# A change to a kernel

A Trainium2 kernel in raw Bass. Each change is traced through the code before it is run; then its result is given, and at the end why.

## The inputs

From the reference program:

~~~python
kernel_name = 'mk_gnn_resnorm_d1_gnn_r32_838e1e'
_drawn_inputs = setup_inputs
def setup_inputs(seed: int=0):
    np.random.seed(seed)
    _w = jnp.asarray
    def _rec_inputs():
        import jax
        import jax.numpy as jnp
        _gk = jax.random.key(seed)
        x = -0.0008691 + 1 * jax.random.normal(jax.random.fold_in(_gk, 1), (50000, 128), jnp.float32)
        src = jax.random.randint(jax.random.fold_in(_gk, 2), (25000,), 0, 50000, jnp.int32)
        dst = jnp.minimum((50000 * jax.random.uniform(jax.random.fold_in(_gk, 3), (25000,)) ** 2.0).astype(jnp.int32), 49999)
        _o = jnp.argsort(dst, stable=True)
        src = src[_o]
        dst = dst[_o]
        edge_attr_16 = -0.000191324 + 0.999809 * jax.random.normal(jax.random.fold_in(_gk, 11), (25000, 16), jnp.float32)
        return (x, src, dst, edge_attr_16)
    x, src, dst, edge_attr_16 = _rec_inputs()
    def _L0_gnn_setup():
        import jax, jax.numpy as jnp
        import numpy as np
        N_NODES = 10000
        N_EDGES = 10000
        IN_CH = 128
        LAYER = 128
        EDGE_DIM = 16
        def _edge_conv(x, src, dst, edge_attr, W, b, denom):
            msg = jnp.concatenate([x[src], edge_attr], axis=1) @ W + b
            s = jax.ops.segment_sum(msg, dst, num_segments=x.shape[0])
            return s / denom[:, None]
        key = jax.random.key(seed)
        ks = jax.random.split(key, 12)
        def w(k, shp):
            fan_in = shp[0]
            return jax.random.normal(k, shp, dtype=jnp.float32) / jnp.sqrt(jnp.float32(fan_in))
        return {'x': jax.random.normal(ks[0], (N_NODES, IN_CH), dtype=jnp.float32), 'edge_attr': jax.random.normal(ks[1], (N_EDGES, EDGE_DIM), dtype=jnp.float32), 'edge_index': jax.random.randint(ks[2], (2, N_EDGES), 0, N_NODES, dtype=jnp.int32), 'W0': w(ks[3], (IN_CH + EDGE_DIM, LAYER)), 'b0': jnp.zeros((LAYER,), jnp.float32), 'W1': w(ks[4], (LAYER + EDGE_DIM, LAYER)), 'b1': jnp.zeros((LAYER,), jnp.float32), 'W2': w(ks[5], (2 * LAYER + EDGE_DIM, LAYER)), 'b2': jnp.zeros((LAYER,), jnp.float32), 'W3': w(ks[6], (3 * LAYER + EDGE_DIM, LAYER)), 'b3': jnp.zeros((LAYER,), jnp.float32)}
    _L0_gnn_all = _L0_gnn_setup()
    _L0_gnn_in = {k: v for k, v in _L0_gnn_all.items() if k in ('W0', 'b0', 'W1', 'b1', 'W2', 'b2', 'W3', 'b3')}
    del _L0_gnn_all
    return {'x': x, 'src': src, 'dst': dst, 'edge_attr_16': edge_attr_16, 'L0_gnn_W0': _L0_gnn_in['W0'], 'L0_gnn_b0': _L0_gnn_in['b0'], 'L0_gnn_W1': _L0_gnn_in['W1'], 'L0_gnn_b1': _L0_gnn_in['b1'], 'L0_gnn_W2': _L0_gnn_in['W2'], 'L0_gnn_b2': _L0_gnn_in['b2'], 'L0_gnn_W3': _L0_gnn_in['W3'], 'L0_gnn_b3': _L0_gnn_in['b3']}
def setup_inputs(seed=0):
    import zlib
    import numpy as np
    out = dict(_drawn_inputs(seed))
    spreads = {'L0_gnn_b0': (0.0, 0.415),
     'L0_gnn_b1': (0.0, 0.477),
     'L0_gnn_b2': (0.0, 0.525),
     'L0_gnn_b3': (0.0, 0.1)}
    factors = {}
    for name, (base, spread) in spreads.items():
        noise = np.random.default_rng([zlib.crc32(name.encode()), seed]).standard_normal(out[name].shape)
        drawn = base * np.exp(spread * noise) if base else spread * noise
        out[name] = jnp.asarray(drawn.astype(out[name].dtype))
    for name, factor in factors.items():
        out[name] = (out[name] * factor).astype(out[name].dtype)
    return out
~~~

## The kernel

This version passes the check below. Parts that the changes do not touch are left out, as marked.

~~~python
import concourse.bass as bass
from concourse import mybir
from concourse.alu_op_type import AluOpType as ALU
from contextlib import ExitStack
P = 128
N, D, E, DE = 50000, 128, 25000, 16
T = (E + P - 1) // P
HALF = 7
BODY = 2 * HALF
IT = T // BODY
CT = 200
CG = 4
CW = CG * P
CIT = CT // (2 * CG)
NSEG = CT * P
WIN = 512
HI = (N + P - 1) // P
EW = DE + 4
EP = 3 * DE + 4
ES64 = 64
UNITS = T // HALF
EQ = 4
NQ = UNITS // EQ
WORDS = 49
FRONT, LAST = 4, 3
BLOCKS = ((0, 0), (0, 1), (0, 2), (1, 0), (1, 1), (2, 0))
EK = DE + 1
ES = len(BLOCKS) * EK
LR = 13
LCH = N // (P * LR)
LREST = N - LCH * LR * P
RING = 3
ZRING = 2
RUNITS = (0, 60, 66, 70, 76, 90, 110, 130, 160, CT)
LUNITS = (0, 20, 40, 50, 60, 70, 80, 110, 150, T)
NU = len(RUNITS) - 1
GS = 12
GN, GPK = CT // 2, 6
RB4 = 4
OHG = 6
W1 = D + 1
LROUND = (None, 8, 8, 8)
LSTAGE = (None, 4, 2)
def spread_chunks(n, places):
    return [(2 * i + 1) * places // (2 * n) for i in range(n)]
LPLACE = [None] + [spread_chunks(n, RUNITS[1] // 2) for n in LROUND[1:]]
SPLACE = [None] + [spread_chunks(n, LUNITS[1] // 2) for n in LSTAGE[1:]]
LNR = LROUND[1]
# ... lines 49 to 54 stand in the diff
LOOK_UNIT, EDGE_UNIT = 6, 13
SPAN = LR * P
ZROWS = 16
NZ = 2 * IT * P * ZROWS
PADROW = N + 176
SCH = T * P // 4
EARLY = 8
EPS = 1e-5
f32, bf16, f16 = mybir.dt.float32, mybir.dt.bfloat16, mybir.dt.float16
i32, u32 = mybir.dt.int32, mybir.dt.uint32
ACT = mybir.ActivationFunctionType
AX = mybir.AxisListType
def nested(e, count, u, end, body):
    if u < end:
        with e.If(count > u):
            body(u)
            nested(e, count, u + 1, end, body)
class Chain:
    def __init__(self, eng, sem):
        self.eng, self.sem, self.base, self.n = eng, sem, 0, 0
    def __call__(self, ins):
        self.n += 1
        ins.then_inc(self.sem, 1)
        self.eng.wait_ge(self.sem, self.base + self.n)
    def begin(self, ins):
        self.n += 1
        ins.then_inc(self.sem, 1)
    def sync(self):
        self.eng.wait_ge(self.sem, self.base + self.n)
    def loop(self, i, per):
        self.start, self.per = self.base + self.n, per
        self.base, self.n = i * per + self.start, 0
    def end(self, count):
        assert self.n == self.per, self.n
        self.base, self.n = count * self.per + self.start, 0
def gnn_kernel(nc, x, dst_t, prev_t, src_t, dst_rows, ea, wt, wr, vt, v3, part_of_block, unit_table, out):
    H = nc.dram_tensor("h_rows", [NSEG + 1, W1], f32).ap()
    TT = nc.dram_tensor("part_rows", [NSEG + 1, 4 * D], f32).ap()
    TT4 = TT.rearrange("r (f c) -> (r f) c", c=D)
    PL = nc.dram_tensor("listed_parts", [T * P, 2 * D], f32).ap()
    ZF = nc.dram_tensor("z_of_nodes", [NZ, D], f32).ap()
    SEA = nc.dram_tensor("sorted_features", [T * P, DE], f32).ap()
    SLD = nc.dram_tensor("src_low_rows", [T, P], f16).ap()
    SDT, SPT, SST = (nc.dram_tensor(f"sorted_{n}_t", [P * (T + 1), 1], i32).ap() for n in ("dst", "prev", "src"))
    with ExitStack() as ctx:
        sb = lambda n, s, d: ctx.enter_context(nc.sbuf_tensor(n, s, d))
        pb = lambda n: ctx.enter_context(nc.psum_tensor(n, [P, 512], f32))
        sem = lambda n: ctx.enter_context(nc.semaphore(n))
        UT = sb("UT", [P, NSEG], f32)
# ... lines 104 to 106 left out
        OH = ECS_[:, 0:OHG * 4 * P].rearrange("p (g j w) -> p g j w", g=OHG, j=2)
        G = sb("G", [P, BODY, W1 + 1], f32)
        SX = sb("SX", [P, 6 * 4 * D], f32)
        S = SX[:, 0:BODY * P].rearrange("p (j w) -> p j w", w=P)
# ... lines 111 to 113 left out
        LROWS = SX[:, 0:2 * LB * D].rearrange("p (b j c) -> p b j c", b=2, c=D)
        US = SX[:, BODY * P:BODY * P + 2 * CW]
        ET = sb("ET", [P, 2, CW], bf16)
        FAR = US[:, 0:HALF * P].rearrange("p (j w) -> p j w", w=P)
# ... lines 118 to 143 left out
        ut_ = sb("unit_table", [P, 5 * NU], f32)
# ... lines 145 to 168 left out
        shift = sb("shift", [P, RING, LR], f32)
        dev = sb("dev", [P, RING, 4, LR], f32)
        stat = sb("stat", [P, RING, LR, 6], f32)
        sd = sb("sd", [P, RING, LR], f32)
        rs = sb("rs", [P, RING, LR], f32)
# ... lines 174 to 177 left out
        first_blocks, second_bits = c0r[:, 0:CT // 2], c0r[:, CT // 2:CT]
# ... lines 179 to 203 left out
        SA = carve([BODY, 2 * P], bf16, 2)
        EF_START = at[0]
        EF = carve([2, EQ * HALF, DE], f32, 4)
        EB = carve([2, EQ * HALF, EP], bf16, 2)
        WEP = EF.rearrange("p b j w -> p (b j w)")[:, 0:6 * D].bitcast(bf16).rearrange("p (c w) -> p c w", w=4 * D)
        EB_END = at[0]
        LA = carve([2, HALF, P], f16, 2)
        OHW = carve([2, HALF, WORDS + 1], f16, 2)
        WI = carve([5, WORDS], i32, 4)
        WF = carve([3, WORDS], f32, 4)
        TAB = carve([2, WORDS], f16, 2)
        JUNK = LA.rearrange("p b j w -> p (b j w)")[:, 0:BODY * 2 * WORDS].rearrange("p (j w) -> p j w", w=2 * WORDS)
# ... lines 216 to 218 left out
        OS = carve([2, HALF * P], f16, 2)
# ... lines 220 to 225 left out
        ECS = carve([2 * CG, len(BLOCKS), EK], bf16, 2)
# ... lines 227 to 232 left out
        PARTS = slice(1, 4 * D + 1)
        at[0] = 0
        XL = carve([RING, LR * D], f32, 4)
        ZL = carve([ZRING, LR * D], f32, 4)
# ... lines 237 to 248 left out
        DB = UT[:, 0:T * P]
        SG = [pb("segp0"), pb("segp1")]
        LP = [pb("lp0"), pb("lp1")]
        TP, XB = pb("tp"), pb("xb")
        HP = [pb("hp0"), pb("hp1")]
        PBANK = HP + SG
        LPB = [h[:, :].bitcast(bf16) for h in LP]
        names = (
# ... lines 257 to 264 left out
            "ln_stat ln_sd shift_ready act_normed rest_in rest_done rest_out link_ln").split()
# ... lines 266 to 269 left out
        ones_built, group_summed, first_added, rest_copied = ([None] + [sem(f"{n}{k}") for k in (1, 2, 3)] for n in ("ones_built", "group_summed", "first_added", "rest_copied"))
# ... lines 271 to 278 left out
        ld_xz, st_o = ([sem(f"{n}{q}") for q in range(RING)] for n in ("ld_xz", "st_o"))
# ... lines 280 to 284 left out
        ut_rows = lambda q, w: UT[:, 2 * q * w:(2 * q + 2) * w].rearrange("p (j w) -> p j w", w=w)[:, :, 0:D]
        plrows = PL.rearrange("(b p) c -> p b c", p=P)
        RBANK = SG + HP
        LN_ROWS = LCH * SPAN
        xv = x[0:LN_ROWS, :].rearrange("(g p r) c -> g p (r c)", p=P, r=LR)
        zv = ZF[0:LN_ROWS, :].rearrange("(g p r) c -> g p (r c)", p=P, r=LR)
        zfill = ZF.rearrange("(g p q r) c -> g p q (r c)", p=P, q=ZROWS // CG, r=CG)
        ov = out[0:LN_ROWS, :].rearrange("(g p r) c -> g p (r c)", p=P, r=LR)
        one = lambda ap, g: ap[bass.ds(g, 1)]
        rows4 = lambda ap: ap.rearrange("o p j c -> (o p) j c")
        tile4 = lambda ap: ap.rearrange("p (j c) -> p j c", c=D)
        within = lambda value, most: nc.s_assert_within(value, 0, most, skip_runtime_bounds_check_because="a block or a row within its window, by the masks and the ranks it is packed from")
        def seg_steps(e):
            e.wait_ge(s["ec_ready"], 1)
            return e.value_load(counts[0:1, 0:1], min_val=1, max_val=CIT)
        def list_counts(e, which):
            e.wait_ge(s["list_ready"], 1)
            return [e.value_load(counts[0:1, c:c + 1], min_val=1, max_val=m) for c, m in which]
        UNITS_R, UNITS_L, GROUPS, PAIRS = (1, NU), (2, NU), (4, CT // 2), (5, T // 2)
        SCATTERS = HALF * 4 * 16
        def unsorted(e):
            e.wait_ge(s["order_known"], 1)
            return e.value_load(counts[0:1, 3:4], min_val=0, max_val=T * P)
        @block.sync
        def _(e):
# ... lines 310 to 335 left out
            e.dma_start(H[0:1, :], ZERO[0:1, 0:W1]).then_inc(s["zrow"], 16)
# ... lines 337 to 342 left out
            def load_features(q):
                b = q % 2
                rows = EF[:, b, :, :].rearrange("p (h j) w -> p h j w", h=EQ)
# ... lines 346 to 348 left out
                with e.If(bad > 0):
                    for h in range(EQ):
                        e.dma_start(rows[:, h, :, :], sea[q][:, h, :, :]).then_inc(ld_ea[b], 4 * (16 // EQ))
                with e.If(bad < 1):
                    for h in range(EQ):
                        e.dma_start(rows[:, h, :, :], eaq[q][:, h, :, :]).then_inc(ld_ea[b], 4 * (16 // EQ))
# ... lines 355 to 371 left out
            n_fill = e.value_load(counts[0:1, 0:1], min_val=1, max_val=CIT)
            for i in range(CIT):
                with e.If(n_fill <= i):
                    for b in (0, 1):
# ... lines 376 to 378 left out
                        e.dma_start(hrows[g], ZERO[:, 0:W1].unsqueeze(1).to_broadcast([P, CG, W1])).then_inc(s["zfill"], 16)
# ... lines 380 to 382 left out
            def store_products(i, b):
# ... lines 384 to 387 left out
                e.dma_start(rows4(one(hrows, g)), HS3[:, b, :, 0:W1]).then_inc(st_p[b], 16)
                e.dma_start(rows4(one(trows, g)), HS3[:, b, :, W1:W1 + 4 * D]).then_inc(st_p[b], 16)
# ... lines 390 to 393 left out
            n_e, n_l = list_counts(e, (UNITS_R, UNITS_L))
# ... lines 395 to 405 left out
            def load_chunk(c):
                b = c % RING
                if c >= RING:
                    e.wait_ge(st_o[b], 16 * (c // RING))
                e.dma_start(XL[:, b, :], xv[c]).then_inc(ld_xz[b], 16)
# ... lines 411 to 413 left out
            def chunk(c):
                if 1 <= c < LCH - 1:
                    load_chunk(c + 1)
            def round_chunks(k):
                for c in range(LROUND[k]):
                    chunk(LBASE[k] + c)
            def l_pairs(body, tail=None):
                def unit(u):
                    for q in range(LUNITS[u] // 2, LUNITS[u + 1] // 2):
                        body(q)
                    if tail:
                        tail(LUNITS[u + 1] // 2)
                unit(0)
                nested(e, n_l, 1, NU, unit)
            def store_rows(k, q):
                w, part = ((W1, 3), (D, 0))[k - 1]
                e.wait_ge(rows_made[k], q + 1)
                e.dma_start(lrows[:, 2 * q:2 * q + 2, part * D:(part + 1) * D], ut_rows(q, w)).then_inc(s["rows_out"], 16)
            def first_pair(q):
                for i, place in enumerate(SPLACE[1]):
                    if max(place - ADDLAG, 0) == q:
                        chunk(SBASE[1] + i)
# ... lines 436 to 448 left out
            def l_batches(part, here, done):
                def unit(u):
                    lo, hi = LUNITS[u] // LB, (LUNITS[u + 1] + LB - 1) // LB
                    for t in range(lo, hi):
                        done(t, min((t + 1) * LB, T) // 2)
                        if t + 2 < hi:
                            load_batch(t + 2, part, here)
                        for w in range(u + 1, NU):
                            if LUNITS[w] <= (t + 2) * LB < LUNITS[w + 1]:
                                with e.If(n_l > w):
                                    load_batch(t + 2, part, here)
                unit(0)
                nested(e, n_l, 1, NU, unit)
            def second_batch(t, end):
                for q in range(t * LB // 2, end):
                    store_rows(2, q)
                    if q in SPLACE[2]:
                        chunk(SBASE[2] + SPLACE[2].index(q))
# ... lines 467 to 487 left out
        def _(e):
# ... lines 489 to 512 left out
            last_node = e.snap(e.to_reg(N - 1))
            last_row = e.snap(e.to_reg(NSEG))
            last_sum = e.snap(e.to_reg(NZ - 1))
            last_part = e.snap(e.to_reg(4 * NSEG + 3))
            bad = unsorted(e)
            with e.If(bad > 0):
                with e.Fori(0, 2 * IT) as i:
# ... lines 520 to 522 left out
                    for j in range(HALF):
                        for dst_, rows_, w in ((SEA, SEF[:, j, :], 0), (SDT, SPAY[:, 0, j:j + 1], 1),
                                               (SST, SPAY[:, 1, j:j + 1], 1), (SPT, SPAY[:, 0, j:j + 1], 2)):
                            g.indirect_dma_start(dst_, bass.IndirectOffsetOnAxis(ap=SPOS[:, w, j:j + 1], axis=0), rows_, None,
# ... lines 527 to 540 left out
            for u in range(UNITS):
# ... lines 542 to 545 left out
                for j in range(HALF):
                    c = u * HALF + j
                    slot = c % BODY
                    g.indirect_dma_start(G[:, slot, 0:D], None, x, bass.IndirectOffsetOnAxis(ap=srci[:, c:c + 1].bitcast(u32), axis=0),
# ... lines 550 to 554 left out
            def scatter_step(i):
                    for b in (0, 1):
# ... lines 557 to 560 left out
                        for j in range(CG):
                            c = q * CG + j
                            g.indirect_dma_start(ZF, bass.IndirectOffsetOnAxis(ap=sum_rows[:, c:c + 1], axis=0), HS3[:, b, j, 3 * D + 1:4 * D + 1], None,
                                                 bounds_check=last_sum, oob_is_err=False).then_inc(scat[b], 16)
            nested(e, n_s, 0, CIT, scatter_step)
            n_e, n_l, n_q = list_counts(e, (UNITS_R, UNITS_L, PAIRS))
            e.wait_ge(s["zrow"], 32)
            n_z = e.value_load(counts[0:1, 6:7], min_val=0, max_val=CIT)
# ... lines 569 to 573 left out
            def gather_x(q):
# ... lines 575 to 578 left out
                for w in (0, 1):
                    b = 2 * q + w
                    g.indirect_dma_start(G[:, 2 * r + w, 0:D], None, x, bass.IndirectOffsetOnAxis(ap=node_x[:, b:b + 1], axis=0),
                                         bounds_check=last_node, oob_is_err=False).then_inc(x_here[r], 16)
            def round_(k, table, last):
                def unit(u):
                    for n in range(RUNITS[u], RUNITS[u + 1]):
                        if n >= GS:
                            e.wait_ge((first_added if k == 1 else group_summed)[k], (n - GS) // 2 + 1)
                        g.indirect_dma_start(G[:, n % GS, 0:W1 if k == 1 else D], None, table, bass.IndirectOffsetOnAxis(ap=take[k - 1][:, n:n + 1], axis=0),
                                             bounds_check=last, oob_is_err=False).then_inc(row_here[k][n % GS // 2], 16)
                unit(0)
                nested(e, n_e, 1, NU, unit)
            def gather_wide(q):
# ... lines 593 to 596 left out
                for w in (0, 1):
                    b = 2 * q + w
                    g.indirect_dma_start(wide_slot(r)[:, w, :], None, TT, bass.IndirectOffsetOnAxis(ap=wide_row[:, b:b + 1], axis=0),
                                         bounds_check=last_row, oob_is_err=False).then_inc(wide_here[r], 16)
            def l_units(unit):
                own = lambda u: unit(LUNITS[u] // 2, LUNITS[u + 1] // 2)
                own(0)
                nested(e, n_l, 1, NU, own)
            def first_rows(lo, hi):
                for q in range(lo, hi + XLAG):
                    if q < hi:
                        gather_wide(q)
                    if q - XLAG >= lo:
                        gather_x(q - XLAG)
                for q in range(hi - WRING, hi):
                    e.wait_ge(parts_out[q % WRING], 16 * (q // WRING + 1))
                e.sem_inc(s["pool_tick"], 1)
            def last_rows(lo, hi):
                for b in range(2 * lo, 2 * hi):
                    if b % LB == 0:
                        e.wait_ge(s["y_normed"], b // LB + 1)
                    g.indirect_dma_start(out, bass.IndirectOffsetOnAxis(ap=node_u[:, b:b + 1], axis=0), UT[:, b * D:(b + 1) * D], None,
# ... lines 619 to 630 left out
            for b in range(RING):
                e.wait_ge(st_o[b], 16 * (LCH // RING))
# ... lines 633 to 638 left out
        def _(e):
            a = nc.scalar
            win = [e.alloc_register(f"awin{j}") for j in range(BODY)]
# ... lines 642 to 644 left out
            def clear(lo, hi):
                return a.copy(UT[:, lo * CW:hi * CW].rearrange("p (c w) -> p c w", w=CW), ZERO[:, :].unsqueeze(1).to_broadcast([P, hi - lo, CW]))
# ... lines 647 to 651 left out
            a.copy(RB[:, 3 * D:4 * D], TP[:, 0:D]).then_inc(s["weights_in"], 1)
            e.wait_ge(s["weights_mm"], 2)
            a.copy(RB[:, 0:2 * D], HP[0][:, 0:2 * D]).then_inc(s["weights_in"], 1)
            e.wait_ge(s["weights_mm"], 3)
            a.copy(M[:, :], TP[:, 0:3 * D]).then_inc(s["weights_in"], 1)
            e.wait_ge(s["weights_mm"], 4)
            a.copy(WEF[0:ES, 0:3 * D], HP[1][0:ES, 0:3 * D]).then_inc(s["weights_in"], 1)
# ... lines 659 to 661 left out
            a.copy(srct[:, :], HP[0][0:T // 2, 0:2 * P]).then_inc(s["src_copied"], 1)
            def row_ones(u):
                rows = S[:, (u % 2) * HALF:(u % 2 + 1) * HALF, :]
# ... lines 665 to 668 left out
                for j in range(HALF):
                    c = u * HALF + j
                    last = a.activation(FAR[:, j, :], iota[:, 0:P], ACT.Abs, bias=rel[:, c:c + 1], scale=-1.0)
                last.then_inc(s["far"], 1)
                e.wait_ge(s["far"], u + 1)
                for lo, hi in ((0, FRONT), (FRONT, HALF)):
                    a.activation(rows[:, lo:hi, :], FAR[:, lo:hi, :], ACT.Relu, bias=unit1[:, 0:1], scale=-1.0).then_inc(s["row_built"], 1)
            def x_out(u):
                for q, lo in ((0, 0), (1, FRONT)):
                    a.load(win[0:1], s0r[0:1, u * HALF + lo:u * HALF + lo + 1])
                    w = a.snap(win[0], min_val=0, max_val=T * P - 1)
# ... lines 680 to 682 left out
                    first = UT[:, bass.ds(w, 1)]
                    a.activation(first, SG[q][:, 0:1], ACT.Identity, bias=first).then_inc(s["x_summed"], 1)
                    a.copy(UT[:, bass.ds(w + 1, CW - 1)], SG[q][:, 1:CW]).then_inc(s["x_summed"], 1)
                    a.copy(UT[:, bass.ds(w + CW, 1)], ZERO[:, 0:1]).then_inc(s["x_summed"], 1)
            clear_at = [*range(LOOK_UNIT), *range(EDGE_UNIT, EDGE_UNIT + IT - LOOK_UNIT)]
            def clear_sums(u):
                for q in (0, 1):
                    e.dma_start(zfill[2 * clear_at.index(u) + q], ZERO[:, :].unsqueeze(1).to_broadcast([P, ZROWS // CG, CW])).then_inc(s["cleared"], 16)
# ... lines 691 to 698 left out
            def edge_hi(i):
                e.wait_ge(s["et_mm"], i * 2 + 2)
                e.sem_inc(s["act_tick"], 1)
                a.copy(ECS[:, :, 0:3, :], ECv[:, bass.ds(i * 2 * CG, 2 * CG), 0:EK].unsqueeze(2).to_broadcast([P, 2 * CG, 3, EK])).then_inc(s["es_hi"], 1)
            def edge_mid(i):
                e.wait_ge(s["es_rest"], i + 1)
                a.copy(ECS[:, :, 3:5, :], ECR[:, :, :].unsqueeze(2).to_broadcast([P, 2 * CG, 2, EK])).then_inc(s["es_mid"], 1)
            def edge_cols(g):
# ... lines 707 to 709 left out
                    e.wait_ge(s["p_mm"], g * 4 + 4)
                a.copy(ET[0:ES, b, :], LPB[b][0:ES, 0:CW]).then_inc(s["et_copied"], 1)
            edge_hi(0)
            edge_mid(0)
            for g in (0, 1):
                edge_cols(g)
            edge_hi(1)
            edge_mid(1)
            def scale_products(i, b):
                g = i * 2 + b
                e.wait_ge(st_p[b], i * 32 + 32)
                if g >= 2:
                    e.wait_ge(scat[b], 64 * i)
                for j in (2, 3):
                    e.wait_ge(s["p_mm"], g * 4 + (j + 9))
                    a.activation(HS3[:, b, j, PARTS], PBANK[j][:, :], ACT.Identity, bias=zero1[:, 0:1], scale=inv[:, g * CG + j:g * CG + j + 1]).then_inc(s["p_act"], 1)
            def step(i):
                for b in (0, 1):
                    scale_products(i, b)
                    if i + 1 < CIT:
                        edge_cols(i * 2 + b + 2)
                if i + 1 == CIT:
                    e.sem_inc(s["et_copied"], 2)
                if i + 2 < CIT:
                    edge_hi(i + 2)
                    edge_mid(i + 2)
            nested(e, n_s, 0, CIT, step)
            n_e, n_l = list_counts(e, (UNITS_R, UNITS_L))
            def sqrt_rows(c):
                b = c % RING
                e.wait_ge(s["ln_stat"], c + 1)
                a.activation(sd[:, b, :], dev[:, b, 1, :], ACT.Sqrt, bias=eps[:, 0:1]).then_inc(s["ln_sd"], 1)
            def norm_rows(c):
                b = c % RING
                e.wait_ge(s["shift_ready"], c + 1)
                for r in range(LR):
                    k = slice(r * D, (r + 1) * D)
                    last = a.activation(XL[:, b, k], XL[:, b, k], ACT.Identity, bias=shift[:, b, r:r + 1], scale=rs[:, b, r:r + 1])
                last.then_inc(s["act_normed"], 1)
                e.wait_ge(s["act_normed"], c + 1)
                e.dma_start(ov[c], XL[:, b, :]).then_inc(st_o[b], 16)
            def chunk(c):
# ... lines 752 to 763 stand in the diff
                e.wait_ge(s["y_var"], t + 2)
                a.activation(sd_l[:, b, 0:n], dev_l[:, b, 1, 0:n], ACT.Sqrt, bias=eps[:, 0:1]).then_inc(s["y_sd"], 1)
                e.wait_ge(s["y_shift"], t + 1)
                for r in range(n):
                    c = t * LB + r
                    last = a.activation(UT[:, c * D:(c + 1) * D], UT[:, c * D:(c + 1) * D], ACT.Identity, bias=shift_l[:, b, r:r + 1], scale=rs_l[:, b, r:r + 1])
                last.then_inc(s["y_normed"], 1)
            def l_unit(u):
                for lo in range(LUNITS[u], LUNITS[u + 1], LB):
                    batch(lo // LB, min(LB, T - lo))
            l_unit(0)
            nested(e, n_l, 1, NU, l_unit)
        @block.vector
        def _(e):
            v = nc.vector
            link = Chain(e, s["dve"])
            for n, c in (("p_vec", 2),):
                e.sem_inc(s[n], c)
            v.memset(EC, 0.0)
            et = slice(0, T)
            e.wait_ge(s["ld_dst"], 16)
            e.wait_ge(s["ld_prev"], 16)
            link(v.tensor_tensor(flag[:, et], dsti[:, et], previ[:, et], ALU.is_lt))
            e.sem_inc(s["flags_in"], 1)
            e.wait_ge(s["flags_mm"], 1)
            link(v.reduce_sum(cf[:, 6:7], TP[:, et], AX.X))
            link(v.tensor_copy(counts[:, 3:4], cf[:, 6:7]))
            e.sem_inc(s["order_known"], 1)
            bad = unsorted(e)
            with e.If(bad > 0):
                slink = Chain(e, s["sort_dve"])
                e.wait_ge(s["const"], 2)
                e.wait_ge(s["ld_src"], 16)
                e.wait_ge(s["ld_bc"], 32)
                slink(v.tensor_copy(DB, DB.bitcast(i32)))
                slink(v.tensor_copy(nl[:, et], dsti[:, et]))
                slink(v.tensor_scalar(SBELOW, iota[:, 0:P], iotap[:, 0:1], None, ALU.is_lt))
                with e.Fori(0, 2 * IT) as i:
                    slink.loop(i, 22 * HALF)
                    for j in range(HALF):
                        c = bass.ds(i * HALF + j, 1)
                        d = nl[:, c]
                        own = UT[:, bass.ds((i * HALF + j) * P, P)]
# ... lines 807 to 825 left out
                slink(v.memset(UT[:, 0:EARLY * CW], 0.0))
# ... lines 827 to 859 left out
            spread = lambda t, lo, n: units(t)[:, :, lo:lo + 1].to_broadcast([P, UNITS, n])
# ... lines 861 to 873 left out
            def window_places(ranks_, width, block, within_):
                link(v.tensor_copy(within_[:, et], block[:, et]))
                v.tensor_scalar(block[:, et], within_[:, et], float(width), None, ALU.mult)
# ... lines 877 to 894 left out
            crows = [e.alloc_register(f"ewin{j}") for j in range(8)]
# ... lines 896 to 910 left out
            def word_ones(c):
# ... lines 912 to 916 left out
                k = slice(c * HALF, (c + 1) * HALF)
# ... lines 918 to 967 left out
            def select(c):
                e.wait_ge(s["look_mm"], c + 1)
                for j in range(HALF):
                    k = slice(c * HALF + j, c * HALF + j + 1)
                    bank, at_ = (LP, HP)[c % 2][j // FRONT], (j % FRONT) * 2 * WORDS
                    last = v.scalar_tensor_tensor(out=JUNK[:, (c % 2) * HALF + j, :], in0=iota2[:, :, :].rearrange("p q w -> p (q w)"),
                                                  scalar=his[:, k], in1=bank[:, at_:at_ + 2 * WORDS], op0=ALU.is_equal, op1=ALU.mult, accum_out=idx[:, k])
                last.then_inc(s["looked"], 1)
# ... lines 976 to 1020 left out
            def edge_parts(q):
# ... lines 1022 to 1026 left out
                hi_, mid, lo = (EB[:, b, :, w:w + DE] for w in (0, EW, EW + DE))
                c = slice(q * EQ * HALF, (q + 1) * EQ * HALF)
# ... lines 1029 to 1034 left out
                link(v.tensor_tensor(lo, f, mid, ALU.subtract))
                e.sem_inc(s["e_split"], 1)
            def edge_ones(c):
                if c >= 2:
                    e.wait_ge(s["e_mm"], c - 1)
                for j in range(HALF):
                    last = v.tensor_scalar(SA[:, (c % 2) * HALF + j, :], iotah[:, :], rela[:, c * HALF + j:c * HALF + j + 1], None, ALU.is_equal)
                last.then_inc(s["e_built"], 1)
            def edge_add(c):
                v.load(crows[0:1], c0r[0:1, c * HALF:c * HALF + 1])
                at_ = v.snap(crows[0], min_val=0, max_val=(CT - 4) * EW)
                e.wait_ge(s["e_mm"], c + 1)
                to = EC[:, bass.ds(at_, (HALF + 1) * EW)].rearrange("p (k w) -> p k w", w=EW)
# ... lines 1048 to 1052 left out
            def list_build(c):
# ... lines 1054 to 1056 left out
                chunk = slice(c * HALF, (c + 1) * HALF)
                v.tensor_tensor(SA2[:, b, :, :], iotah[:, 0:P].unsqueeze(1).to_broadcast([P, HALF, P]),
                                list_lo[:, chunk].unsqueeze(2).to_broadcast([P, HALF, P]), ALU.is_equal)
                link(v.tensor_tensor(HOT[:, b, :, :], iota[:, 0:HALF + 1].unsqueeze(1).to_broadcast([P, HALF, HALF + 1]),
                                     list_hi[:, chunk].unsqueeze(2).to_broadcast([P, HALF, HALF + 1]), ALU.is_equal))
                v.tensor_tensor(V32[:, b, :, :, :], V4[:, chunk, :].unsqueeze(2).to_broadcast([P, HALF, HALF + 1, 4]),
                                HOT[:, b, :, :].unsqueeze(3).to_broadcast([P, HALF, HALF + 1, 4]), ALU.mult).then_inc(s["a_built"], 1)
            def list_add(c):
                v.load(crows[1:2], list_block[0:1, c * HALF:c * HALF + 1])
                at_ = v.snap(crows[1], min_val=0, max_val=CT * 4)
                e.wait_ge(s["a_mm"], c + 1)
                to = AC[:, bass.ds(at_, (HALF + 1) * 4)]
# ... lines 1069 to 1098 left out
            def list_ranks():
# ... lines 1100 to 1115 left out
                for words, of, n, radix in ((second_bits, wlo, GPK, 2.0), (first_blocks, nodec, GPK // 2, 256.0)):
# ... lines 1117 to 1129 left out
                col = lambda q: ut_[:, q * NU:(q + 1) * NU]
                for at_, starts, sizes, total in ((1, 0, 1, cf[:, 1:2]), (4, 0, 2, cf[:, 1:2]), (2, 3, 1, cf[:, 6:7]), (5, 3, 4, cf[:, 6:7])):
                    link(v.scalar_tensor_tensor(out=wlo[:, 0:NU], in0=col(starts), scalar=total, in1=col(sizes), op0=ALU.is_lt, op1=ALU.mult, accum_out=cf[:, 3:4]))
# ... lines 1133 to 1190 left out
            nested(e, n_s, 3, CIT, step)
            n_e, n_l, n_g, n_q = list_counts(e, (UNITS_R, UNITS_L, GROUPS, PAIRS))
            lnk = Chain(e, s["link_ln"])
            def row_stats(b, rows, cols, src_):
                for r in range(rows):
                    last = v.bn_stats(stat[cols, b, r, :], src_[cols, r * D:(r + 1) * D])
                lnk(last)
                sm, var, df, vs = (dev[cols, b, q, 0:rows] for q in range(4))
                even, odd = stat[cols, b, 0:rows, 1], stat[cols, b, 0:rows, 4]
                v.tensor_tensor(sm, even, odd, ALU.add)
                v.tensor_tensor(vs, stat[cols, b, 0:rows, 2], stat[cols, b, 0:rows, 5], ALU.add)
                lnk(v.tensor_tensor(df, even, odd, ALU.subtract))
                lnk(v.scalar_tensor_tensor(out=df, in0=df, scalar=0.25, in1=df, op0=ALU.mult, op1=ALU.mult))
                return v.scalar_tensor_tensor(out=var, in0=vs, scalar=1.0 / D, in1=df, op0=ALU.mult, op1=ALU.add)
            al = slice(0, P)
            def stats_chunk(c):
                b = c % RING
                e.wait_ge(ld_xz[b], 32 * (c // RING + 1))
                lnk(v.tensor_tensor(XL[:, b, :], XL[:, b, :], ZL[:, c % ZRING, :], ALU.add))
                row_stats(b, LR, al, XL[:, b, :]).then_inc(s["ln_stat"], 1)
            def norm_chunk(c):
                b = c % RING
                e.wait_ge(s["ln_sd"], c + 1)
                lnk(v.reciprocal(rs[:, b, :], sd[:, b, :]))
                v.scalar_tensor_tensor(out=shift[:, b, :], in0=dev[:, b, 0, :], scalar=-0.5, in1=rs[:, b, :], op0=ALU.mult, op1=ALU.mult).then_inc(s["shift_ready"], 1)
            def chunk(c):
                stats_chunk(c)
                if c:
                    norm_chunk(c - 1)
            def build_ones(k, g):
                if g >= OHG:
                    e.wait_ge(group_summed[k], g - OHG + 1)
                if k == 1:
                    j = (2 * g) % GS
                    v.tensor_copy(G[:, j:j + 2, W1], pay[:, 2 * g:2 * g + 2])
                for j in (0, 1):
                    last = v.tensor_scalar(OH[:, g % OHG, j, :], iota[:, :], rel[:, 2 * g + j:2 * g + j + 1], None, ALU.is_equal)
                last.then_inc(ones_built[k], 1)
            def add_first(k, g, word, n):
                width = W1 if k == 1 else D
                bank = RBANK[g % RB4]
                w = within(v.snap((v.snap(word, min_val=0, max_val=2 ** 24 - 1) >> 8 * n & 255) * width), (T - 1) * width)
                e.wait_ge(group_summed[k], g + 1)
                if k == 1:
                    j = (2 * g) % GS
                    v.tensor_copy(l1_of_src[:, 2 * g:2 * g + 2], G[:, j:j + 2, 0])
                if g == 0:
                    v.tensor_copy(UT[:, 0:width], bank[:, 0:width]).then_inc(first_added[k], 1)
                else:
# ... lines 1240 to 1247 stand in the diff
                    for g in range(lo, hi + LAG):
                        if g < hi:
                            build_ones(k, g)
                        o = g - lo - LAG
                        if o >= 0:
                            if o % 3 == 0:
                                v.load(crows[0:1], first_blocks[0:1, lo + o:lo + o + 1])
                            add_first(k, lo + o, crows[0], o % 3)
                        if u == 0 and g < hi and g in LPLACE[k]:
                            chunk(LBASE[k] + LPLACE[k].index(g))
                unit(0)
                nested(e, n_e, 1, NU, unit)
                e.wait_ge(first_added[k], n_g)
                e.wait_ge(rest_copied[k], n_g)
                e.sem_inc(s["tick"], 1)
            def l_units(unit):
                own = lambda u: unit(LUNITS[u] // 2, LUNITS[u + 1] // 2)
                own(0)
                nested(e, n_l, 1, NU, own)
            def add_x(q):
                r = q % WRING
                e.wait_ge(x_here[r], X_BEFORE + 32 * (q // WRING + 1))
                own = wide_slot(r)[:, :, 2 * D:3 * D]
                v.tensor_tensor(own, own, G[:, 2 * r:2 * r + 2, 0:D], ALU.add).then_inc(s["z_added"], 1)
            def first_rows(lo, hi):
                for q in range(lo, hi + ADDLAG):
                    if q < hi:
                        r = q % WRING
                        rows = wide_slot(r)
                        e.wait_ge(wide_here[r], 32 * (q // WRING + 1))
                        v.tensor_copy(node_x[:, 2 * q:2 * q + 2], rows[:, :, 3 * D + 1]).then_inc(s["node_here"], 1)
                        for w in (0, 1):
                            b = 2 * q + w
                            own = UT[:, b * W1:b * W1 + D]
                            v.scalar_tensor_tensor(out=own, in0=own, scalar=rows[:, w, 3 * D:3 * D + 1], in1=rows[:, w, 0:D], op0=ALU.mult, op1=ALU.add)
                        v.tensor_copy(inv_l[:, 2 * q:2 * q + 2], rows[:, :, 3 * D])
                        v.tensor_copy(node_l[:, 2 * q:2 * q + 2], rows[:, :, 3 * D + 1]).then_inc(rows_made[1], 1)
                        if q in SPLACE[1]:
                            chunk(SBASE[1] + SPLACE[1].index(q))
                    if q - ADDLAG >= lo:
                        add_x(q - ADDLAG)
                for q in range(hi - WRING, hi):
                    e.wait_ge(parts_out[q % WRING], 16 * (q // WRING + 1))
                e.sem_inc(s["tick"], 1)
            def second_rows(lo, hi):
                for q in range(lo, hi):
# ... lines 1294 to 1296 left out
                    for w in (0, 1):
                        b = 2 * q + w
                        own = UT[:, b * D:(b + 1) * D]
                        last = v.scalar_tensor_tensor(out=own, in0=own, scalar=inv_l[:, b:b + 1], in1=LROWS[:, t % 2, b % LB, :], op0=ALU.mult, op1=ALU.add)
                    last.then_inc(rows_made[2], 1)
                    if q in SPLACE[2]:
                        chunk(SBASE[2] + SPLACE[2].index(q))
            def stats_batch(t, n):
                b = t % 2
                e.wait_ge(px_in[b], 16 * (t // 2 + 1))
                for r in range(n):
                    o = t * LB + r
                    own = UT[:, o * D:(o + 1) * D]
                    last = v.scalar_tensor_tensor(out=own, in0=own, scalar=inv_l[:, o:o + 1], in1=LROWS[:, b, r, :], op0=ALU.mult, op1=ALU.add)
                last.then_inc(s["z_made"], 1)
                e.wait_ge(s["z_made"], t + 1)
                for r in range(n):
                    o = t * LB + r
                    last = v.bn_stats(stat_l[:, b, r, :], UT[:, o * D:(o + 1) * D])
                lnk(last)
# ... lines 1317 to 1328 left out
            def last_rows(lo, hi):
                ts = [(b // LB, min(LB, T - b)) for b in range(2 * lo, 2 * hi, LB)]
# ... lines 1331 to 1336 left out
            q = slice(0, LREST)
# ... lines 1338 to 1347 left out
            own_col = UT[:, 0:T * W1].rearrange("p (b w) -> p b w", w=W1)[:, :, D]
# ... lines 1349 to 1373 left out
            norm_chunk(LCH - 1)
            l_units(last_rows)
        @block.tensor
        def _(e):
# ... lines 1378 to 1400 left out
            for w in (0, 1):
                last = t.transpose(HP[0][0:T // 2, w * P:(w + 1) * P], src_low[:, w * (T // 2):(w + 1) * (T // 2)], identf)
            last.then_inc(s["src_turned"], 1)
            xwin = [e.alloc_register(f"xwin{j}") for j in range(2)]
            ewin = [e.alloc_register(f"ewin_pe{j}") for j in range(1)]
            def block_start(word, j, step):
# ... lines 1407 to 1409 left out
                return within(t.snap(t.snap(word, min_val=0, max_val=2 ** 27 - 1) >> bits & 7 * step), (HALF - 1) * step)
            def row_start(word, j):
# ... lines 1412 to 1414 left out
                return within(t.snap(t.snap(word, min_val=0, max_val=2 ** 27 - 1) >> bits & 511), (FRONT - 1) * P)
            def x_unit(u):
                t.load(xwin, xpack[0:1, u::UNITS])
                for q, lo, hi in ((0, 0, FRONT), (1, FRONT, HALF)):
# ... lines 1419 to 1421 left out
                    for j in range(lo, hi):
                        slot = (u % 2) * HALF + j
                        w = row_start(xwin[q], j - lo)
                        if j == lo:
# ... lines 1426 to 1428 left out
                        t.matmul(SG[q][:, bass.ds(w, P)], G[:, slot, 0:D], S[:, slot, :], start=False, stop=j == hi - 1).then_inc(s["summed"], 1)
            def edge_chunk(c):
                b, q = c % 2, c // EQ
                t.load(ewin, epack[0:1, c:c + 1])
# ... lines 1433 to 1436 left out
                for j in range(HALF):
                    k = block_start(ewin[0], j, ES64)
                    for w in (0, 1):
                        last = t.matmul(LP[b][:, bass.ds(k + w * ES64, EP)], SA[:, b * HALF + j, w * P:(w + 1) * P],
                                        EB[:, q % 2, (c % EQ) * HALF + j, 0:EP], start=False, stop=j == HALF - 1 and w == 1)
                last.then_inc(s["e_mm"], 1)
            def word_sums(c):
                e.wait_ge(s["oh_built"], c + 1)
                for j in range(HALF):
                    last = t.matmul(TP[:, 0:WORDS], LA[:, c % 2, j, :], OHW[:, c % 2, j, 0:WORDS], start=c + j == 0, stop=c == UNITS - 1 and j == HALF - 1)
                last.then_inc(s["tab_mm"], 1)
            def edge_turn(g):
# ... lines 1449 to 1452 left out
                for j in range(CG):
                    last = t.transpose(LPB[b][0:ES, j * P:(j + 1) * P], ECS[:, b * CG + j, :, :].rearrange("p c w -> p (c w)"), ident[:, :])
                last.then_inc(s["et_mm"], 1)
            def look_up(c):
# ... lines 1457 to 1460 left out
                for j in range(HALF):
                    bank, at_ = (LP, HP)[b][j // FRONT], (j % FRONT) * 2 * WORDS
                    last = t.matmul(bank[:, at_:at_ + 2 * WORDS], OS[:, b, j * P:(j + 1) * P], TAB[:, :, :].rearrange("p q w -> p (q w)"), start=True, stop=True)
                last.then_inc(s["look_mm"], 1)
# ... lines 1465 to 1468 left out
            def list_chunk(c):
# ... lines 1470 to 1473 left out
                for j in range(HALF):
                    last = t.matmul(HP[b][:, 0:(HALF + 1) * 4], SA2[:, b, j, :], V32[:, b, j, :, :].rearrange("p k w -> p (k w)"), start=j == 0, stop=j == HALF - 1)
                last.then_inc(s["a_mm"], 1)
            for u in range(UNITS):
# ... lines 1478 to 1485 left out
                elif u < EDGE_UNIT:
# ... lines 1487 to 1501 left out
            def products(g):
                b = g % 2
                e.wait_ge(s["et_copied"], g + 3)
                for j in range(CG):
                    e.wait_ge(s["p_vec" if j < 2 else "p_act"], g * 2 + (j % 2 + 1))
                    c = slice(j * P, (j + 1) * P)
                    t.matmul(PBANK[j][:, :], ET[:, b, c], WE[:, :], start=True, stop=False)
                    t.matmul(PBANK[j][:, 0:3 * D], UT[:, (g * CG + j) * P:(g * CG + j + 1) * P], M[:, :], start=False, stop=True).then_inc(s["p_mm"], 1)
# ... lines 1510 to 1530 left out
            nested(e, n_s, 2, CIT, step)
            n_e, = list_counts(e, (UNITS_R,))
# ... lines 1533 to 1535 left out
            def sum_group(k, g, off):
                width, first = (W1, 1) if k == 1 else (D, 0)
                bank = RBANK[g % RB4]
                e.wait_ge(ones_built[k], g + 1)
                if g >= RB4:
                    e.wait_ge(first_added[k], g - RB4 + 1)
                    e.wait_ge(rest_copied[k], g - RB4 + 1)
                t.matmul(bank[:, 0:3 * width], ZH[:, 0:P], ZH[:, 0:3 * width], start=True, stop=False)
                e.wait_ge(row_here[k][g % (GS // 2)], 32 * (2 * g // GS + 1))
                for j in (0, 1):
                    slot = (2 * g + j) % GS
                    for w in (0, 1):
                        at_ = w * width if j == 0 else off * width + w * width
                        last = t.matmul(bank[:, bass.ds(at_, width)], OH[:, g % OHG, j, w * P:(w + 1) * P], G[:, slot, first:first + width],
                                        start=False, stop=j == 1 and w == 1)
                last.then_inc(group_summed[k], 1)
            for k in (1, 2, 3):
                def unit(u):
                    lo, hi = RUNITS[u] // 2, RUNITS[u + 1] // 2
                    for g in range(lo, hi):
                        n = (g - lo) % GPK
                        if n == 0:
                            t.load(ewin, second_bits[0:1, g:g + 1])
                        sum_group(k, g, t.snap(t.snap(ewin[0], min_val=0, max_val=2 ** GPK - 1) >> n & 1))
                unit(0)
                nested(e, n_e, 1, NU, unit)
def kernel(x, src, dst, edge_attr_16, L0_gnn_W0, L0_gnn_b0, L0_gnn_W1, L0_gnn_b1, L0_gnn_W2, L0_gnn_b2, L0_gnn_W3, L0_gnn_b3):
# ... lines 1563 to 1583 left out
    run, blk = np.array(RUNITS), np.array(LUNITS)
    starts = lambda a: np.concatenate([[-1], a[1:-1] * P])
    table = np.concatenate([starts(run), np.ones(NU), np.diff(run) // 2, starts(blk), np.diff(blk) // 2])
# ... lines 1587 to 1596 left out
~~~

## The check

Each version is built for the chip and then run in the instruction-level simulator with its race detector on. The run must end, and the outputs must be finite and agree with the reference within bounds. A version can fail by a data race, a semaphore race, a deadlock, NaN or inf, wrong values, a read of memory that it has not written, or a refusal by the build. The simulator fills memory that was never written with NaN and refuses most reads of bytes that still belong to an earlier tile. The race detector takes semaphore waits and drains, with what follows from them, as order. Queue order serves between TensorE's matmuls and transposes, except in the row-tile case below; on another engine it does not order a compute instruction's write after an earlier compute instruction's read, whatever the distance. It also counts as data races, when nothing orders them, two engines on one PSUM bank and 32-partition quadrant, reads included; two matmuls from different row tiles of one tiling mode into one bank and quadrant; and two Pool instructions in which different Q7 cores both read or both write the same 16 partitions, the cores being counted from each operand's start partition. A wait on an engine's compute instruction covers its earlier compute instructions. Most reads of SBUF or PSUM bytes last written under another tensor's name are refused, padding included.

## Change 1, to the kernel above

~~~diff
--- before.py
+++ after.py
@@ -49,6 +49,7 @@
 XLAG = 2
 WRING = 6
 ADDLAG = 3
+LAG = 4
 LBASE = (None, 0, LNR + LSTAGE[1], LNR + LSTAGE[1] + LROUND[2] + LSTAGE[2])
 SBASE = (None, LNR, LNR + LSTAGE[1] + LROUND[2])
 LB = 10
@@ -752,12 +753,56 @@
                 sqrt_rows(c)
                 if c:
                     norm_rows(c - 1)
-            for c in range(LNR):
-                chunk(c)
+            awin = e.alloc_register("rest_blocks")
+            def rest_copy(k, g, o):
+                width = W1 if k == 1 else D
+                if o % 3 == 0:
+                    a.load([awin], first_blocks[0:1, g:g + 1])
+                w = within(a.snap((a.snap(awin, min_val=0, max_val=2 ** 24 - 1) >> 8 * (o % 3) & 255) * width), (T - 1) * width)
+                e.wait_ge(group_summed[k], g + 1)
+                if g:
+                    e.wait_ge(rest_copied[k], g)
+                a.copy(UT[:, bass.ds(w + width, 2 * width)], RBANK[g % RB4][:, width:3 * width]).then_inc(rest_copied[k], 1)
+            def norm_piece(c, lo, hi):
+                b = c % RING
+                if lo == 0:
+                    e.wait_ge(s["shift_ready"], c + 1)
+                for r in range(lo, hi):
+                    q = slice(r * D, (r + 1) * D)
+                    last = a.activation(XL[:, b, q], XL[:, b, q], ACT.Identity, bias=shift[:, b, r:r + 1], scale=rs[:, b, r:r + 1])
+                if hi == LR:
+                    last.then_inc(s["act_normed"], 1)
+                    e.wait_ge(s["act_normed"], c + 1)
+                    e.dma_start(ov[c], XL[:, b, :]).then_inc(st_o[b], 16)
+            def act_round(k):
+                def unit(u):
+                    lo, hi = RUNITS[u] // 2, RUNITS[u + 1] // 2
+                    rows = []
+                    for g in range(lo, hi + LAG):
+                        o = g - lo - LAG
+                        if o >= 0:
+                            rest_copy(k, lo + o, o)
+                        if u == 0 and g in LPLACE[k]:
+                            c = LBASE[k] + LPLACE[k].index(g)
+                            for piece in rows:
+                                norm_piece(*piece)
+                            sqrt_rows(c)
+                            rows = [(c - 1, r, min(r + 4, LR)) for r in range(0, LR, 4)] if c else []
+                        elif rows:
+                            norm_piece(*rows.pop(0))
+                    for piece in rows:
+                        norm_piece(*piece)
+                unit(0)
+                nested(e, n_e, 1, NU, unit)
+            act_round(1)
             e.wait_ge(s["y_var"], 1)
             a.activation(sd_l[0:LREST, 0, 0:1], dev_l[0:LREST, 0, 1, 0:1], ACT.Sqrt, bias=eps[0:LREST, 0:1]).then_inc(s["y_sd"], 1)
-            for c in range(LNR, LCH):
+            for c in range(LNR, LBASE[2]):
                 chunk(c)
+            act_round(2)
+            for c in range(SBASE[2], LBASE[3]):
+                chunk(c)
+            act_round(3)
             norm_rows(LCH - 1)
             def batch(t, n):
                 b = t % 2
@@ -1240,8 +1285,6 @@
                     e.wait_ge(rest_copied[k], g)
                     to = UT[:, bass.ds(w, width)]
                     v.tensor_tensor(to, to, bank[:, 0:width], ALU.add).then_inc(first_added[k], 1)
-                v.tensor_copy(UT[:, bass.ds(w + width, 2 * width)], bank[:, width:3 * width]).then_inc(rest_copied[k], 1)
-            LAG = 4
             def round_(k):
                 def unit(u):
                     lo, hi = RUNITS[u] // 2, RUNITS[u + 1] // 2
~~~

### Trace

1. Hunks in order.
 - Hunk 1 makes `LAG = 4` a module constant.
 - Hunk 2 (scalar engine) replaces the plain loops over `chunk(c)` with `act_round(1..3)`. New `rest_copy` reads `first_blocks` and columns `width:3*width` of `RBANK[g % RB4]`, writes `UT`, and increments `rest_copied[k]`. New `norm_piece` touches `XL`, `shift`, `rs`, `act_normed`, `st_o`.
 - Hunk 3 (vector engine) removes the copy into `UT[w + width ...]` that incremented `rest_copied[k]`, and the local `LAG`.

2. Constants. `LNR` = 8, so `LBASE` = (None, 0, 12, 22) and `SBASE` = (None, 8, 20). `LCH` = 50000 // 1664 = 30. Vector's `build_ones`/`add_first` loop still finds `LAG` = 4 globally. The scalar chunks are 0..7 in `act_round(1)`, 8..11 plain, 12..19 in `act_round(2)`, 20..21 plain, 22..29 in `act_round(3)`, then `norm_rows(29)`. Every chunk is covered once.

3. Are the normalised pieces complete? `LPLACE` spreads 8 chunks over 30 places: 1, 5, 9, 13, 16, 20, 24, 28. At place 5 (c = 1) `rows` becomes (0, 0..4), (0, 4..8), (0, 8..12), (0, 12..13), four pieces. Places 6, 7 and 8 pop three, and the fourth is flushed at place 9 before `sqrt_rows(2)`. From place 13 to 16 only two are popped and the rest is flushed at 16. The loop `for piece in rows: norm_piece(*piece)` at the end of the unit flushes chunk 6. Chunk 7 is normalised by the plain `chunk(8)`. Complete.

4. Can the engines block each other? At place g, vector does `add_first` for o = g - 4, then `stats_chunk(c)` and `norm_chunk(c - 1)`. Scalar does `rest_copy` for the same o, then `sqrt_rows(c)`, which needs `ln_stat` >= c+1 from vector. Of scalar, vector's add at o waits only for `rest_copied` >= o, an earlier copy. `norm_chunk(c - 1)` needs `ln_sd` >= c, given at the previous place. A piece of c - 1 needs `shift_ready` >= c, which vector gives at place g. TensorE needs `first_added` and `rest_copied` >= g-3. Loads of chunk c+1 need the store of c-2, issued before then. No cycle appears.

5. New operands. Width `3 * W1` = 387 fp32, below 512, so the read stays in one bank. ScalarE may read PSUM, and the destination is SBUF fp32. `within` bounds w by (T-1)*width = 195*129 = 25155 and the last column written by 25155+387 = 25542, below `NSEG` = 25600. Legal.

6. Who reads the bank of group g, and what orders them? `sum_group(k, g)` increments `group_summed[k]` to g+1. Vector's `add_first` does `e.wait_ge(group_summed[k], g + 1)` and reads `bank[:, 0:width]`. Scalar's `rest_copy` does `e.wait_ge(group_summed[k], g + 1)`, then, if g, `e.wait_ge(rest_copied[k], g)`, and reads `RBANK[g % RB4][:, width:3 * width]`.
 Group 0, k = 1: both wait for `group_summed[1]` >= 1. Vector runs `v.tensor_copy(UT[:, 0:width], bank[:, 0:width])` from `SG[0]` columns 0..128, and scalar reads `SG[0]` columns 129..386. Neither waits for the other.

7. Does another line order the two reads? Scalar's first chunk wait is at place 1, whereas `rest_copy(1, 0, 0)` is at place 4. At place 4 there is no chunk, so scalar's last wait on vector is from place 1, before vector's `add_first(0)`. In the other direction, vector at g = 0 has no `rest_copied` wait, and at g = 1 it waits for `rest_copied` >= 1, which covers copy 0 but not copy 1. So add g and copy g are open to each other. A middle trip is the same: g = 10, bank `HP[0]`, vector waits for `rest_copied` >= 10, scalar for `rest_copied` >= 10, and copy 10 gives 11. The Trainium skill's PSUM page says that two engines on one bank and quadrant collide even when both read, and in disjoint columns. The check counts this as a data race. The fault holds on every group, in every round.

8. Does the removed copy take an order away on vector itself? Hunk 3's context begins at line 1240, the first line under `else:`: `e.wait_ge(rest_copied[k], g)`. Formerly vector's copy for g-1 raised that count after add g-1, so the wait covered the add. Now scalar raises it, and the branch has no wait on `first_added[k]`. Add g reads and writes `UT[:, bass.ds(w, width)]`, where w may equal that of add g-1 if both groups start in one block. TensorE's wait before group g reaches only `first_added[k]` >= g-3. The accumulations then form an unordered read after write whenever two starts coincide; the VectorE page says its pipeline flush does not make this safe. Whether starts coincide depends on the data and on lines left out.

9. Disjointness in `UT` between engines. Add g writes from w to w+width; copy g+1 writes from w'+width with w' >= w if the starts do not fall, so it does not touch add g's block. Add g+1 at w' may read what copy g wrote, and `rest_copied` >= g+1 orders that. The bank's refill by TensorE waits for both `first_added` and `rest_copied`, so reuse four groups later is closed.

10. Other waits. `act_normed` is raised once per chunk at `hi == LR` and waited for as c+1, unchanged. `first_blocks` is loaded every third group by scalar, with three 8-bit fields as on vector. Scalar waited for `list_ready` in `list_counts` before this. The writers' details are left out, and nothing printed argues against them.

11. Weighing. Progress, chunk coverage and bounds hold. The certain fault is step 7: vector and scalar read one PSUM bank on all partitions with only the common `group_summed[k]` wait, from group 0 of round 1. The vector accumulation of step 8 is a second, data-dependent race of the same class. The expected result is a data race reported as a PSUM bank conflict at the first group.

Verdict before the run: it fails with a data race (chance of passing: 4 in 100).

### Result

The version failed with a data race.

~~~text
PsumBankConflict: PSUM bank conflict (core 0): Activation READ(segp0) and the earlier DVE READ(segp0) both use PSUM bank 0, partitions 0-31, and nothing orders them: the earlier instruction is DVE instruction #1220 and engine Activation is only synchronized with DVE instructions through #1209.
Prior Instruction I-17003 : DVE TensorCopy out=[dt.float32@UT_set:[[25600, 128], [1, 129]]] in=[dt.float32@segp0_set:[[512, 128], [1, 129]]]  update:S[first_added1]++1
Current Instruction I-7507 : ACT TensorCopy out=[dt.float32@UT_set:R[Activation_tmp_7516][[25600, 128], [1, 258]]] in=[dt.float32@segp0_set+129:[[512, 128], [1, 258]]]  update:S[rest_copied1]++1
~~~

## Trying a fix

Steps 6 and 7 found it: DVE instruction #1220 reads `segp0` columns 0..128 and Activation, synchronized only through #1209, reads from 129. `rest_copy` needs a wait for `first_added[k]` at g + 1, which also closes step 8 through `rest_copied`.

~~~diff
--- before.py
+++ after.py
@@ -763,4 +763,5 @@
                 if g:
                     e.wait_ge(rest_copied[k], g)
+                e.wait_ge(first_added[k], g + 1)
                 a.copy(UT[:, bass.ds(w + width, 2 * width)], RBANK[g % RB4][:, width:3 * width]).then_inc(rest_copied[k], 1)
             def norm_piece(c, lo, hi):
~~~

Copy g now follows add g, and add g+1 already waits for copy g, so bank reads and `UT` accesses alternate across the engines. The new risk is a deadlock: scalar at a place needs vector's add of that place, while vector needs scalar only from earlier places, so no cycle closes. Left-out users of `UT`, likely ordered through vector, remain the larger doubt. Chance of passing: 84 in 100.

The patched version passed the check.

The run confirms that `e.wait_ge(first_added[k], g + 1)` orders the two readers and that no deadlock appears; the patched version was not run on a chip. It cures the fault, giving up the overlap of add g with copy g and with the later copies that could run ahead of it. A wait in `add_first` for copy g could part the reads too, but would leave adjacent adds with no chunk between them unordered. The forecast's "likely ordered through vector" guesses at left-out lines.

## Why change 1 failed

The rule comes from the check: two engines on one bank and quadrant need an order, even if both only read. Before the change `add_first` made both reads, so no two reading engines met. A chip can give wrong results: the PSUM page records read against read, also at disjoint columns, as `PSUM_COLLISION` with mostly wrong data when the accesses overlap.

The trace in hindsight. Step 7 decided it, on group 0.

Step 3 is false where it says that the loop `for piece in rows: norm_piece(*piece)` at the end of the unit "flushes chunk 6". In round 1 `rows` is filled at place 28, g runs on to 33, and the four pieces are popped at places 29, 30, 31 and 32; the final loop finds an empty list. Coverage still holds.

Step 8's second fault, adjacent adds on vector, was not shown by a run of its own and depends on block starts, which come from the drawn data and from left-out lines. Its "whenever two starts coincide" is too wide: at a place with a chunk, such as place 5, the `lnk` waits in `stats_chunk` order the add of that place before the next add. The patched version lacks it: copy g-1 waits for `first_added[k]` >= g, and add g waits for `rest_copied[k]` >= g. That version's pass also supports the progress and bounds found in steps 4 and 5.

To carry over. When part of a PSUM bank's evacuation moves to another engine, check that on each quadrant which both engines read, one read is ordered after the other's completion, directly or through another engine, since a shared wait on the matmul leaves two reads free to collide, even in disjoint columns. Check too whether the moved instruction's semaphore had been ordering its old neighbours.
